# A change to a kernel

A Trainium2 kernel in Tile. Each change is traced through the code before it is run; then its result is given, and at the end why.

## The inputs

From the reference program:

~~~python
kernel_name = 'mk_decoder_postln_d4_seqx_r8_d1dc69'
~~~

The reference program's inputs, by name, type and shape:

~~~text
x: float32 [8, 128, 128]
ctx_1024: float32 [8, 128, 128]
mask_Bx1xSxS2_bk1: bool [8, 1, 128, 128]
L0_attn_Wk: float32 [128, 128]
L0_attn_Wv: float32 [128, 128]
L0_attn_Wr: float32 [128, 128]
L0_attn_time_decay: float32 [128]
L0_attn_time_first: float32 [128]
L0_xattn_gamma_media: float32 [128]
L0_xattn_beta_media: float32 [128]
L0_xattn_gamma_lat: float32 [128]
L0_xattn_beta_lat: float32 [128]
L0_xattn_Wq: float32 [128, 1024]
L0_xattn_bq: float32 [1024]
L0_xattn_Wkv: float32 [128, 2048]
L0_xattn_bkv: float32 [2048]
L0_xattn_Wo: float32 [1024, 128]
L0_xattn_bo: float32 [128]
L0_ffn_router_w: float32 [8, 128]
L0_ffn_w13: float32 [8, 128, 512]
L0_ffn_w2: float32 [8, 256, 128]
L1_attn_rot_w: float32 [3, 128]
L1_attn_scale: float32 [1]
L1_attn_bias: float32 []
L1_xattn_Wq: float32 [128, 128]
L1_xattn_bq: float32 [128]
L1_xattn_Wk: float32 [128, 128]
L1_xattn_bk: float32 [128]
L1_xattn_Wv: float32 [128, 128]
L1_xattn_bv: float32 [128]
L1_xattn_Wo: float32 [128, 128]
L1_xattn_bo: float32 [128]
L1_ffn_w_gate: float32 [384, 128]
L1_ffn_w_up: float32 [384, 128]
L1_ffn_w_down: float32 [128, 384]
L2_attn_mix_k: float32 [1, 1, 128]
L2_attn_mix_v: float32 [1, 1, 128]
L2_attn_mix_r: float32 [1, 1, 128]
L2_attn_W_key: float32 [128, 128]
L2_attn_W_value: float32 [128, 128]
L2_attn_W_receptance: float32 [128, 128]
L2_attn_W_output: float32 [128, 128]
L2_attn_time_decay: float32 [16]
L2_attn_time_first: float32 [16]
L2_xattn_wq: float32 [128, 128]
L2_xattn_bq: float32 [128]
L2_xattn_wk: float32 [128, 128]
L2_xattn_bk: float32 [128]
L2_xattn_wv: float32 [128, 128]
L2_xattn_bv: float32 [128]
L2_xattn_wo: float32 [128, 128]
L2_xattn_bo: float32 [128]
L2_ffn_ln1_w: float32 [128]
L2_ffn_ln2_w: float32 [128]
L2_ffn_wq: float32 [128, 128]
L2_ffn_wk: float32 [128, 64]
L2_ffn_wv: float32 [128, 64]
L2_ffn_wo: float32 [128, 128]
L2_ffn_router_w: float32 [128, 8]
L2_ffn_w_gate: float32 [8, 128, 448]
L2_ffn_w_up: float32 [8, 128, 448]
L2_ffn_w_down: float32 [8, 448, 128]
L3_attn_A_log: float32 [64]
L3_attn_WB: float32 [64, 128]
L3_attn_WC: float32 [128, 64]
L3_attn_D: float32 [128]
L3_attn_Wg: float32 [64, 128]
L3_attn_bg: float32 [64]
L3_attn_Wout: float32 [128, 128]
L3_attn_bout: float32 [128]
L3_attn_gamma: float32 [128]
L3_attn_beta: float32 [128]
L3_ffn_router_w: float32 [160, 128]
L3_ffn_expert_bias: float32 [160]
L3_ffn_w_gate: float32 [160, 64, 128]
L3_ffn_w_down: float32 [160, 128, 64]
L3_ffn_w_gate_shared: float32 [64, 128]
L3_ffn_w_down_shared: float32 [128, 64]
~~~

## The kernel

This version passes the check below. Parts that the changes do not touch are left out, as marked.

~~~python
from contextlib import ExitStack
import numpy as np
import concourse.bass as bass
import concourse.tile as tile
from concourse import bass_isa, mybir
from concourse._compat import with_exitstack
F32 = mybir.dt.float32
BF16 = mybir.dt.bfloat16
U8 = mybir.dt.uint8
U32 = mybir.dt.uint32
I32 = mybir.dt.int32
AF = mybir.ActivationFunctionType
ALU = mybir.AluOpType
AX = mybir.AxisListType
PSUM = bass.MemoryType.PSUM
DRAM = bass.MemoryType.DRAM
P = 128
B = 8
T = 128
D = 128
NT = B * T
NH = 16
HD = 8
FMAX = float(np.finfo(np.float32).max)
FMIN = float(np.finfo(np.float32).tiny)
ROUND = 12582912.0
MASKED = -3.0e38
SCALE0 = float(np.float32(P ** -0.5))
RSQRT8 = float(np.float32(1.0) / np.sqrt(np.float32(8.0)))
CONST = {}
_at = 0
for _name, _n in (
    ("ident", 128),
# ... lines 34 to 41 left out
    ("tidx", 128),
    ("ones", 128),
    ("below", 80),
    ("index", 1),
# ... lines 46 to 85 left out
for _name, _n in (
# ... lines 87 to 97 left out
    ("ebias", 160),
# ... lines 99 to 112 left out
for _name, _n in (
# ... lines 114 to 116 left out
    ("wb3", 64),
    ("wg3", 64),
    ("wc3", 128),
    ("rw3", 160),
    ("wgs", 64),
    ("wds", 128),
):
    MISC[_name] = (_at, _at + _n)
    _at += _n
NMISC = _at
E0, I0 = 8, 256
E2, M2 = 8, 448
CH8 = 4
LAG8 = 12
# ... lines 131 to 136 stand in the diff
def tile_decoder(
    ctx: ExitStack,
    tc: tile.TileContext,
    x_nat: bass.AP,
    x_T: bass.AP,
    ctx_nat: bass.AP,
    ctx_T: bass.AP,
    mask: bass.AP,
    consts: bass.AP,
    vecs: bass.AP,
    rows: bass.AP,
    squares: bass.AP,
    misc: bass.AP,
    w_q0: bass.AP,
    w_kv0: bass.AP,
    w_o0: bass.AP,
    w_moe0: bass.AP,
    w_quant: bass.AP,
    w_moe2: bass.AP,
    w_moe3: bass.AP,
    out: bass.AP,
):
    nc = tc.nc
    const = ctx.enter_context(tc.tile_pool(name="const", bufs=1))
    state = ctx.enter_context(tc.tile_pool(name="state", bufs=2))
    work = ctx.enter_context(tc.tile_pool(name="work", bufs=3))
# ... lines 163 to 168 stand in the diff
    def two_pools():
        nonlocal ps_mm, ps_sc
        ps_mm = banks.enter_context(tc.tile_pool(name="ps_mm", bufs=2, space=PSUM))
        ps_sc = banks.enter_context(tc.tile_pool(name="ps_sc", bufs=2, space=PSUM))
    ps_mm = ps_sc = None
    two_pools()
    dram = ctx.enter_context(tc.tile_pool(name="dram", bufs=1, space=DRAM))
    xT0 = state.tile([P, NT], F32, tag="xT", name="xT_in")
    nc.sync.dma_start(out=xT0, in_=x_T)
    sq_sb = const.tile([P, len(SQUARE), D], F32, name="sq_sb")
    nc.sync.dma_start(out=sq_sb[:, 0:3], in_=squares[:, 0:3])
    vec_sb = const.tile([P, NVEC], F32, name="vec_sb")
    nc.scalar.dma_start(out=vec_sb, in_=vecs)
    x0 = state.tile([P, B, D], F32, tag="x", name="x_in")
    nc.scalar.dma_start(out=x0, in_=x_nat)
    const_sb = const.tile([P, NCONST], F32, name="const_sb")
    nc.scalar.dma_start(out=const_sb, in_=consts)
    ctx_sb = const.tile([P, B, D], F32, name="ctx_sb")
    nc.sync.dma_start(out=ctx_sb, in_=ctx_nat)
    wq0_sb = stream.tile([P, 8, P], F32, tag="w", name="wq0_sb")
    nc.sync.dma_start(out=wq0_sb, in_=w_q0)
    wkv0_sb = stream.tile([P, 16, P], F32, tag="w", name="wkv0_sb")
    nc.sync.dma_start(out=wkv0_sb, in_=w_kv0)
    row_sb = const.tile([P, NROW], F32, name="row_sb")
    nc.scalar.dma_start(out=row_sb, in_=rows.partition_broadcast(P))
    wo0_sb = stream.tile([P, 8, D], F32, tag="w", name="wo0_sb")
    nc.sync.dma_start(out=wo0_sb, in_=w_o0)
    misc_sb = const.tile([P, NMISC], F32, name="misc_sb")
# ... lines 197 to 206 stand in the diff
        return const_sb[:, a:b]
    def vec(name, n=P, at=0, cols=1):
        a = VEC[name][0] + at
        return vec_sb[:n, a : a + cols]
    def row(name):
        a, b = ROW[name]
        return row_sb[:, a:b]
    def sq(name):
        return sq_sb[:, SQUARE.index(name), :]
    def msc(name, n=P):
# ... lines 217 to 223 stand in the diff
        return t
    eps5 = fill(1e-5, "eps5")
# ... lines 226 to 234 stand in the diff
    turn = [0]
    def copy(dst, src):
        turn[0] += 1
        if turn[0] % 2:
            nc.vector.tensor_copy(dst, src)
        else:
            nc.scalar.copy(dst, src)
    def mm(dst, lhsT, rhs, start=True, stop=True):
        nc.tensor.matmul(dst, lhsT, rhs, start=start, stop=stop)
    def half(ap, i):
        return ap[:, i * 512 : (i + 1) * 512]
    def tok(ap, b):
        return ap[:, b * T : (b + 1) * T]
    def spread(ap, n):
        return ap.unsqueeze(2).to_broadcast([ap.shape[0], ap.shape[1], n])
    def repeat(ap, n):
        return ap.unsqueeze(1).to_broadcast([ap.shape[0], n, ap.shape[1]])
    def project(lhsT, rhs, evac, m=P):
        for i in range(2):
            ps = ps_mm.tile([P, 512], F32, tag="mm", name="ps_proj")
            mm(ps[:m], lhsT, half(rhs, i))
            evac(i, ps[:m])
    def to_T(src, evac):
        ps = ps_tr.tile([P, 4, P], F32, tag="tr", name="ps_T")
        for i in range(4):
            nc.tensor.transpose(ps[:, i, :], src[:, i, :], ident)
        evac(ps)
    def root_inv(var, n, eps, tag):
# ... lines 263 to 265 left out
        nc.vector.reciprocal(r, sd)
        return r
    def normed(dst, src):
        mv = small.tile([P, 4, 2], F32, tag="ln_mv", name="ln_mv")
        for i in range(4):
            st = small.tile([P, 6], F32, tag="ln_st", name="ln_st")
            nc.vector.bn_stats(st, src[:, i, :])
            nc.vector.bn_aggr(mv[:, i, :], st)
        r = root_inv(mv[:, :, 1], 4, eps5, "ln")
        for i in range(4):
            nc.vector.tensor_scalar(
                dst[:, i, :], src[:, i, :], mv[:, i, 0:1], r[:, i : i + 1], ALU.subtract, ALU.mult
            )
    def rms_normed(dst, src):
        ms = small.tile([P, 4], F32, tag="rms_ms", name="rms_ms")
        for i in range(4):
            sqr = work.tile([P, D], F32, tag="rms_sq", name="rms_sq")
            nc.scalar.activation(sqr, src[:, i, :], AF.Square, accum_out=ms[:, i : i + 1])
# ... lines 284 to 286 left out
        for i in range(4):
            nc.vector.tensor_scalar_mul(dst[:, i, :], src[:, i, :], r[:, i : i + 1])
    def biased(x, name, biases=None):
        xb = work.tile([P, B, D], F32, tag="xb", name="xb", bufs=1)
        nc.gpsimd.tensor_tensor(xb, x, repeat(row(name) if biases is None else biases, B), ALU.add)
        return xb
    class Finish:
# ... lines 294 to 296 left out
            self.xT = None if last else state.tile([P, NT], F32, tag="xT", name="x_T")
        def norm(self, i, delta):
            part = slice(4 * i, 4 * i + 4)
            h = delta
            if self.resid is not None:
                h = work.tile([P, 4, D], F32, tag="fin_h", name="fin_h", bufs=2)
                nc.vector.tensor_tensor(h, delta, self.resid[:, part, :], ALU.add)
            normed(self.x[:, part, :], h)
            if self.last:
                nc.sync.dma_start(out=out[:, part, :], in_=self.x[:, part, :])
        def turn(self, i):
            if not self.last:
                to_T(
                    self.x[:, 4 * i : 4 * i + 4, :],
                    lambda ps: nc.scalar.copy(half(self.xT, i), ps.rearrange("p a b -> p (a b)")),
# ... lines 312 to 318 left out
    def mm_out(lhsT, rhs, i, n=P):
        ps = ps_out.tile([P, 4, D], F32, tag="out", name="ps_o")
        for j in range(4):
            mm(ps[:, j, :], tok(lhsT, 4 * i + j)[:n], rhs)
        return ps
    def softmax8(lg):
        mx = small.tile([P, B], F32, tag="g_mx", name="g_mx")
        nc.vector.tensor_reduce(mx, lg, AX.X, ALU.max)
        sh = small.tile([P, B, 8], F32, tag="g_sh", name="g_sh")
        nc.vector.tensor_tensor(sh, lg, spread(mx, 8), ALU.subtract)
# ... lines 329 to 331 left out
        nc.vector.tensor_reduce(sm, ex, AX.X, ALU.add)
        rs = small.tile([P, B], F32, tag="g_rs", name="g_rs")
        nc.vector.reciprocal(rs, sm)
        pr = small.tile([P, B, 8], F32, tag="g_pr", name="g_pr")
        nc.vector.tensor_tensor(pr, ex, spread(rs, 8), ALU.mult)
        return pr
    def top2(xt, rw, eps):
        lg = ps_out.tile([P, B, 8], F32, tag="out", name="ps_lg")
        for b in range(B):
            mm(lg[:, b, :], tok(xt, b), rw)
        pr = softmax8(lg)
        shape = [P, B, 8, 8]
        other = pr.unsqueeze(2).to_broadcast(shape)
        own = pr.unsqueeze(3).to_broadcast(shape)
        gt = work.tile(shape, F32, tag="g_gt", name="g_gt", bufs=1)
        nc.vector.tensor_tensor(gt, other, own, ALU.is_gt)
        eq = work.tile(shape, F32, tag="g_eq", name="g_eq", bufs=1)
        nc.vector.tensor_tensor(eq, other, own, ALU.is_equal)
        eqf = eq.rearrange("p b e j -> p b (e j)")
        nc.vector.tensor_tensor(eqf, eqf, repeat(cst("tri"), B), ALU.mult)
        nc.vector.tensor_tensor(gt, gt, eq, ALU.add)
        rank = small.tile([P, B, 8], F32, tag="g_rank", name="g_rank")
        nc.vector.tensor_reduce(rank, gt, AX.X, ALU.add)
        sel = small.tile([P, B, 8], F32, tag="g_sel", name="g_sel")
        nc.vector.scalar_tensor_tensor(sel, rank, 2.0, pr, ALU.is_lt, ALU.mult)
        sm = small.tile([P, B], F32, tag="g_sm", name="g_sm")
        nc.vector.tensor_reduce(sm, sel, AX.X, ALU.add)
# ... lines 359 to 361 left out
        nc.vector.reciprocal(rs, sm)
        w = small.tile([P, B, 8], F32, tag="g_w", name="g_w", bufs=1)
        nc.vector.tensor_tensor(w, sel, spread(rs, 8), ALU.mult)
        return w
    vaug = []
    def make_vaug():
        pool = before_l3.enter_context(tc.tile_pool(name="va", bufs=1))
        for j in range(4):
# ... lines 370 to 372 left out
            vaug.append(t)
    def attention16(pool, qT, kT, values, heads, hm, mask_of, done):
        oT = pool.tile([P, NT], F32, tag="at_oT", name="at_oT", bufs=1)
        banks.close()
        ps_s4 = banks.enter_context(tc.tile_pool(name="ps_s4", bufs=1, space=PSUM))
        ps, pT, avs, o, sh = {}, {}, {}, {}, {}
        def scores(b):
            kx = pool.tile([P, 4, T], F32, tag="kx", name="kx", bufs=2)
            nc.gpsimd.tensor_tensor(kx, repeat(tok(kT, b), 4), spread(cst(hm), T), ALU.mult)
            ps[b] = [ps_s4.tile([P, 2, 4, T], F32, tag=f"s4{k}", name="ps_s") for k in range(2)]
            mask = mask_of(b)
            if mask is not None:
                for g in range(4):
                    mm(ps[b][g // 2][:, g % 2], ident_bf, repeat(mask, 4), True, False)
            for g in range(4):
                rows = slice(32 * g, 32 * g + 32)
                mm(ps[b][g // 2][:, g % 2], tok(qT, b)[rows], kx[rows], mask is None, True)
        def shifted(b):
            sh[b] = [None, None]
            nmx = [None, None]
            for k in (1, 0):
# ... lines 394 to 396 left out
                nc.vector.tensor_reduce(nmx[k], flat, AX.X, ALU.max, negate=True)
# ... lines 398 to 402 left out
            nc.vector.tensor_tensor(
                sh[b][0].rearrange("p g i t -> p (g i) t"), flat, spread(nmx[0], T), ALU.add
            )
        def probs(b, g):
            p = pool.tile([P, 4, T], F32, tag="pT", name="at_pT", bufs=6)
            to_T(sh[b][g // 2][:, g % 2], lambda t: nc.scalar.activation(p, t, AF.Exp))
            pT[b, g] = p
        def outputs(b):
            av = ps_out.tile([P, 4, T], F32, tag="out", name="ps_av")
            for g in (2, 3, 0, 1):
                p = pT.pop((b, g))
# ... lines 414 to 417 left out
        def natural(b):
# ... lines 419 to 421 left out
            t = ps_out.tile([P, 4, P], F32, tag="out", name="ps_av")
            for i in range(4):
                nc.tensor.transpose(t[:, i, :], avs[b][:, i, :], ident)
            heads_of = t.rearrange("p g (i c) -> p (g i) c", c=32)
            nc.vector.reciprocal(rs, heads_of[:, :, HD])
            nc.vector.tensor_tensor(o[b // 4][:, b % 4], heads_of[:, :, 0:HD], spread(rs, HD), ALU.mult)
        def gathered(i):
            to_T(
                o[i].rearrange("p a h d -> p a (h d)"),
                lambda t: copy(half(oT, i), t.rearrange("p a b -> p (a b)")),
            )
        with tc.manual_schedule(engines={mybir.EngineType.PE}):
            scores(0)
            values(0)
            for b in range(B + 3):
# ... lines 437 to 444 left out
                if 1 < b <= B + 1:
                    natural(b - 2)
                if b < B:
                    probs(b, 2)
                    probs(b, 3)
                if b + 1 < B:
                    scores(b + 1)
                if b < B:
                    probs(b, 0)
                    probs(b, 1)
                if b in (5, 9):
                    gathered(b // 4 - 1)
                if b == 7:
                    done(0, oT, 1)
# ... lines 459 to 465 stand in the diff
        nc.vector.tensor_reduce(am, blocks, AX.X, ALU.max, apply_absolute_value=True)
        s = pool.tile([P, 36], F32, name="wq_s")
        nc.vector.tensor_scalar(s, am, 1.0 / 7.0, 1e-12, ALU.mult, ALU.max)
        r = pool.tile([P, 36], F32, name="wq_r")
        nc.vector.reciprocal(r, s)
        q = pool.tile([P, 36, 32], F32, name="wq_q")
        nc.vector.tensor_tensor(q, blocks, spread(r, 32), ALU.mult)
        nc.vector.tensor_scalar(q, q, ROUND, -ROUND, ALU.add, ALU.add)
        nc.vector.tensor_scalar(q, q, -8.0, 7.0, ALU.max, ALU.min)
        nc.vector.tensor_tensor(q, q, spread(s, 32), ALU.mult)
        qw = q.rearrange("p (a c) k -> p a (c k)", c=4)
        for g in range(3):
            ps = ps_tr.tile([P, 4, P], F32, tag="tr", name="ps_T")
            for i in range(3):
                nc.tensor.transpose(ps[:, i, :], qw[:, 3 * g + i, :], ident)
            copy(quantT[:, 3 * g : 3 * g + 3, :], ps[:, 0:3, :])
    def l0_attn(x, xT):
        with tc.tile_pool(name="l0a", bufs=1) as pool:
# ... lines 484 to 489 left out
            project(sq("L0r"), xT, lambda i, ps: nc.scalar.activation(half(r, i), ps, AF.Sigmoid))
            def scan(i, ps):
                for j in range(4):
                    nc.vector.tensor_tensor_scan(
                        tok(s, 4 * i + j),
                        nw.to_broadcast([P, T]),
                        tok(ps, j),
# ... lines 497 to 505 left out
    keep0 = early.enter_context(tc.tile_pool(name="l0k", bufs=1))
# ... lines 507 to 511 left out
    def fold_weights():
        with tc.tile_pool(name="l0p", bufs=1) as fold:
            for dst, lhs, rhs in ((qk0, wq0_sb, wkv0_sb), (vo0, wkv0_sb[:, 8:16], wo0_sb)):
                for g in range(2):
                    ps = ps_mm.tile([P, 4, P], F32, tag="mm", name="ps_w")
                    for j in range(4):
                        mm(ps[:, j, :], lhs[:, 4 * g + j, :], rhs[:, 4 * g + j, :])
                    if dst is qk0:
                        nc.scalar.activation(dst[:, 4 * g : 4 * g + 4, :], ps, AF.Copy, scale=SCALE0)
                    else:
                        nc.vector.tensor_copy(dst[:, 4 * g : 4 * g + 4, :], ps)
            both = tile_of(fold, "x0_bb", [P, 8])
            nc.vector.tensor_tensor(both, vec("bq0", cols=8), vec("bk0", cols=8), ALU.mult)
            ones = tile_of(fold, "x0_one", [P, P])
            nc.gpsimd.memset(ones, 1.0)
            ps = ps_sc.tile([P, 3, 8], F32, tag="sc", name="ps_b")
            for h in range(8):
                mm(ps[:, 0, h : h + 1], wkv0_sb[:, h, :], vec("bq0", at=h))
                mm(ps[:, 1, h : h + 1], wq0_sb[:, h, :], vec("bk0", at=h))
            mm(ps[:, 2, :], ones, both)
            nc.vector.tensor_scalar_mul(bias0, ps, SCALE0)
            ps = ps_out.tile([P, D], F32, tag="out", name="ps_r")
            for h in range(8):
                mm(ps, vec("bv0", at=h).to_broadcast([P, P]), wo0_sb[:, h, :], h == 0, h == 7)
            nc.vector.tensor_tensor(row0, ps, row("bo0"), ALU.add)
    def normed_side(side, src, names):
        for i in range(2):
            part = slice(4 * i, 4 * i + 4)
            n = work.tile([P, 4, D], F32, tag="x0_n", name="x0_n", bufs=2)
            normed(n, src[:, part, :])
            to_T(
                n,
                lambda ps: nc.vector.tensor_scalar(
                    kvT[:, part, side, :], ps, vec(names[0]), vec(names[1]), ALU.mult, ALU.add
                ),
            )
            nat = kv_nat[side][:, part, :]
            nc.gpsimd.tensor_tensor(nat, n, repeat(row(names[0]), 4), ALU.mult)
            nc.gpsimd.tensor_tensor(nat, nat, repeat(row(names[1]), 4), ALU.add)
    def l0_xattn(x, xT):
        normed_side(0, ctx_sb, ("g_media", "b_media"))
        fold_weights()
        xb = biased(x, None, row0)
        with tc.tile_pool(name="l0x", bufs=2) as pool:
            normed_side(1, x, ("g_lat", "b_lat"))
            cps = ps_out.tile([P, B, 8], F32, tag="out", name="ps_c")
# ... lines 558 to 560 left out
            nc.vector.tensor_tensor(cq, cps, repeat(bias0[:, 2, :], B), ALU.add)
            qs, pTs, oTs, sc, outs = {}, {}, {}, {}, {}
            f = Finish(xb)
            def queries(b):
                q = tile_of(pool, "x0_q", [P, 8, T], bufs=3)
                for g in range(2):
                    ps = ps_mm.tile([P, 4, T], F32, tag="mm", name="ps_q")
                    for j in range(4):
                        mm(ps[:, j, :], qk0[:, 4 * g + j, :], kvT[:, b, 1, :])
                    four = slice(4 * g, 4 * g + 4)
                    nc.vector.tensor_tensor(q[:, four, :], ps, spread(bias0[:, 0, four], T), ALU.add)
# ... lines 572 to 574 left out
                ps = ps_sc.tile([P, 2, 256], F32, tag="sc", name="ps_s")
# ... lines 576 to 578 left out
            def probs(u):
# ... lines 580 to 587 left out
                pr = tile_of(pool, "x0_p", [P, 2, 256], bufs=3)
# ... lines 589 to 597 left out
            def turned(u, pr):
                b, hp = divmod(u, 4)
                if hp == 0:
                    pTs[b] = tile_of(pool, "x0_pT", [P, 2, 8, T])
                to_T(
                    pr.rearrange("p j (s t) -> p (j s) t", s=2),
                    lambda t: copy(
                        pTs[b][:, :, 2 * hp : 2 * hp + 2, :].rearrange("p s j t -> p j s t"),
                        t.rearrange("p (j s) t -> p j s t", s=2),
                    ),
                )
            def gathered(b, g):
                if g == 0:
                    oTs[b] = tile_of(pool, "x0_oT", [P, 8, T])
                po = ps_mm.tile([P, 4, T], F32, tag="mm", name="ps_oT")
# ... lines 613 to 646 left out
    def experts8(pool, xt, acc, w, load, nk, ck):
        for e in range(8):
            gate, up, down = load(e)
            for i in range(2):
                hT = tile_of(pool, "e_h", [P, nk, 512])
                for c in range(nk):
                    pg = ps_mm.tile([P, 512], F32, tag="mm", name="ps_g")
                    mm(pg[:ck], gate[:, c * ck : (c + 1) * ck], half(xt, i))
                    pu = ps_sc.tile([P, 512], F32, tag="sc", name="ps_u")
# ... lines 656 to 659 left out
                po = ps_out.tile([P, 4, D], F32, tag="out", name="ps_o")
# ... lines 661 to 668 left out
    def packed8(pool, xt, rw, eps, weights, inter, name):
# ... lines 670 to 672 left out
        loaded, spans, hs, accs = {}, {}, {}, []
# ... lines 674 to 676 left out
                ps = ps_tr.tile([P, 4, P], F32, tag="tr", name="ps_T")
# ... lines 678 to 697 left out
        def up(k):
            c, i = divmod(k, 2)
            gate, up_, _ = chunk(c)
            pg = ps_mm.tile([P, 512], F32, tag="mm", name="ps_g")
            mm(pg, gate, half(xt, i))
            pu = ps_sc.tile([P, 512], F32, tag="sc", name="ps_u")
            mm(pu, up_, half(xt, i))
            g = tile_of(pool, "e_g", [P, 512], bufs=3)
            nc.scalar.activation(g, pg, AF.Silu)
            h = tile_of(pool, "e_h", [P, 512], bufs=LAG8 + 1)
            nc.vector.tensor_tensor(h, g, pu, ALU.mult)
            hs[k] = h
# ... lines 710 to 712 left out
        def down(k):
            c, i = divmod(k, 2)
            mm(acc[i], chunk(c)[2], hs.pop(k), c == 0, c == n - 1)
        with tc.manual_schedule(engines={mybir.EngineType.PE}):
            for k in range(2 * n + LAG8):
                if k == LAG8 - 3:
                    weights_out()
                if k == LAG8:
                    acc = [ps_out.tile([P, 512], F32, tag="out", name="ps_acc") for _ in range(2)]
# ... lines 722 to 731 left out
            ps = ps_tr.tile([P, 4, P], F32, tag="tr", name="ps_T")
# ... lines 733 to 736 left out
    def l0_ffn(x, xT):
        with tc.tile_pool(name="l0f", bufs=2) as pool:
            w = top2(xT, msc("rw0"), 1e-6)
            acc = tile_of(pool, "e_acc", [P, B, D], bufs=1)
# ... lines 741 to 751 left out
    def l1_attn(x, xT):
        with tc.tile_pool(name="l1a", bufs=2) as pool:
            def few(tag, n=3):
                return tile_of(pool, tag, [P, n], bufs=1)
            c_, s_ = vec("rot_c", cols=3), vec("rot_s", cols=3)
# ... lines 757 to 782 left out
            def delta(i):
                ps = ps_sc.tile([P, 4, T], F32, tag="sc", name="ps_s")
# ... lines 785 to 790 left out
                pr = tile_of(pool, "l1_p", [P, 4, T])
# ... lines 792 to 798 left out
                po = ps_out.tile([P, 4, D], F32, tag="out", name="ps_o")
# ... lines 800 to 814 left out
    def xattn16(x, xT, pre, bq, bk, bv, bo, mask_of):
        xb = biased(x, bo)
        with tc.tile_pool(name="xa" + pre, bufs=2) as pool:
# ... lines 818 to 847 left out
    def l1_ffn(x, xT):
        qmax = 32767.0
        with tc.tile_pool(name="l1f", bufs=1) as pool:
# ... lines 851 to 869 left out
            up, gate, sig = wide("q_up"), wide("q_gate"), wide("q_sig")
# ... lines 871 to 884 left out
            def delta(i):
                ps = ps_out.tile([P, 4, D], F32, tag="out", name="ps_o")
                for j in range(4):
                    for c in range(3):
                        at = c * NT + (4 * i + j) * T
# ... lines 890 to 892 left out
    def l2_attn(x, xT):
        with tc.tile_pool(name="l2a", bufs=1) as pool:
# ... lines 895 to 961 left out
    def l2_ffn(x, xT):
        with tc.tile_pool(name="l2x", bufs=1) as keep:
            x2 = tile_of(keep, "l2_x2", [P, B, D])
            def rms_T(pool, src, w, tag):
                dst = tile_of(pool, tag)
                for i in range(2):
                    n = tile_of(pool, "rms_n", [P, 4, D], bufs=2)
                    rms_normed(n, src[:, 4 * i : 4 * i + 4, :])
                    to_T(
                        n,
                        lambda ps: nc.scalar.activation(
                            half(dst, i), ps.rearrange("p a b -> p (a b)"), AF.Copy, scale=vec(w)
                        ),
                    )
                return dst
            with tc.tile_pool(name="l2at", bufs=1) as pool:
                hT = rms_T(pool, x, "ln1", "l2_hT")
                def turned(a, b, tag):
                    dst, sw = tile_of(pool, tag), tile_of(pool, "l2_sw")
                    def view(ap):
                        return ap.rearrange("p (b t) -> p b t", t=T)
                    project(
                        sq(b),
                        hT,
                        lambda i, ps: nc.vector.tensor_tensor(
                            view(half(sw, i)), view(ps), repeat(cst("sin"), 4), ALU.mult
                        ),
                    )
                    def rest(i, ps):
                        nc.vector.tensor_tensor(view(half(dst, i)), view(ps), repeat(cst("cos"), 4), ALU.mult)
                        nc.gpsimd.tensor_tensor(half(dst, i), half(dst, i), half(sw, i), ALU.add)
                    project(sq(a), hT, rest)
                    return dst
                qT, kT = turned("f2q", "f2qs", "l2_q"), turned("f2k", "f2ks", "l2_k")
                def values(i):
                    pv = ps_out.tile([P, 4, 64], F32, tag="out", name="ps_v")
                    for j in range(4):
                        mm(pv[:, j, :], tok(hT, 4 * i + j), msc("wv2"))
                    for j in range(4):
                        copy(vaug[j][:, 0:8, 0:HD], pv[:, j, :].rearrange("p (h d) -> p h d", d=HD))
                def done(i, oT, step):
                    if step == 0:
                        part = slice(4 * i, 4 * i + 4)
                        nc.vector.tensor_tensor(x2[:, part, :], mm_out(oT, sq("f2o"), i), x[:, part, :], ALU.add)
                attention16(pool, qT, kT, values, lambda h: h // 2, "hm4s", lambda b: causal_bf, done)
            with tc.tile_pool(name="l2m", bufs=2) as pool:
# ... lines 1008 to 1010 left out
                return finish(xx, packed8(pool, hT, msc("rw2"), 0.0, w_moe2, M2, "w2_d"))
    def l3_attn(x, xT):
        S = 64
        xb = biased(x, "bout")
        with tc.tile_pool(name="l3a", bufs=1) as pool:
            a = tile_of(pool, "l3_A", [S, 1])
            nc.scalar.activation(a, vec("a_log", S), AF.Exp)
            g, u, st = (tile_of(pool, t, [S, NT]) for t in ("l3_g", "l3_u", "l3_st"))
            project(
                msc("wg3"),
                xT,
                lambda i, ps: nc.scalar.activation(half(g, i), ps, AF.Sigmoid, bias=vec("bg", S)),
                S,
            )
            project(
                msc("wb3"),
# ... lines 1027 to 1030 left out
            for b in range(B):
                nc.vector.tensor_tensor_scan(
                    tok(st, b), a.to_broadcast([S, T]), tok(u, b), 0.0, ALU.mult, ALU.add
                )
            dx = tile_of(pool, "l3_dx", [P, B, D])
            nc.gpsimd.tensor_tensor(dx, x, repeat(row("d3"), B), ALU.mult)
            nc.gpsimd.tensor_tensor(dx, dx, x, ALU.add)
            hT = tile_of(pool, "l3_hT")
            for i in range(2):
                h = tile_of(pool, "l3_h", [P, 4, D], bufs=2)
                nc.vector.tensor_tensor(h, mm_out(st, msc("wc3", S), i, S), dx[:, 4 * i : 4 * i + 4, :], ALU.add)
                n = tile_of(pool, "l3_n", [P, 4, D], bufs=2)
                normed(n, h)
                to_T(
# ... lines 1045 to 1052 left out
                    ),
                )
            return finish(xb, lambda i: mm_out(hT, sq("a3o"), i))
    def l3_xattn(x, xT):
        with tc.tile_pool(name="l3x", bufs=2) as pool:
            def delta(i):
                ps = ps_mm.tile([P, 4, T], F32, tag="mm", name="ps_h")
                for j in range(4):
                    mm(ps[:, j, :], tok(ctxT_sb, 4 * i + j), tok(xT, 4 * i + j))
                aT = tile_of(pool, "l3_a", [P, 4, T])
                nc.scalar.activation(aT, ps, AF.Gelu_apprx_tanh)
                po = ps_out.tile([P, 4, D], F32, tag="out", name="ps_o")
                for j in range(4):
                    mm(po[:, j, :], aT[:, j, :], ctx_sb[:, 4 * i + j, :])
# ... lines 1067 to 1221 stand in the diff
            return f.x, f.xT
    def load_w3():
        pool = ctx.enter_context(tc.tile_pool(name="l3w", bufs=1))
        w = pool.tile([P, H3, 2, P], F32, name="w3")
        for c in range(0, H3, CH3):
            nc.sync.dma_start(out=w[:, c : c + CH3], in_=w_moe3[:, c : c + CH3])
        return w
    w3 = None
    layers = [
        l0_attn, l0_xattn, l0_ffn,
        l1_attn, l1_xattn, l1_ffn,
        l2_attn, l2_xattn, l2_ffn,
        l3_attn, l3_xattn, l3_ffn,
    ]
    x, xT = x0, xT0
    for layer in layers:
        if layer is l1_attn:
            make_vaug()
        x, xT = layer(x, xT)
        if layer is l0_xattn:
            early.close()
        if layer is l2_ffn:
            before_l3.close()
            w3 = load_w3()
def _constants():
    c = np.zeros((P, NCONST), np.float32)
    def put(name, a):
        lo, hi = CONST[name]
        c[:, lo:hi] = a
    i = np.arange(P)
    put("ident", np.eye(P))
    put("bones", i[:, None] // HD == i[None, :] // HD)
    j = np.zeros((P, P))
    j[i, i ^ 1] = np.where(i % 2 == 0, 1.0, -1.0)
    put("jsign", j)
    own = i[:, None] % 32 // HD == np.arange(4)[None, :]
    put("hm4", own)
    put("hm4s", own * RSQRT8)
    put("causal", np.where(i[None, :] <= i[:, None], 0.0, MASKED))
    inv = np.float32(1.0) / np.float32(10000.0) ** (np.arange(0, HD, 2, dtype=np.float32) / np.float32(HD))
    ang = (np.arange(T, dtype=np.float32)[:, None] * inv[None, :]).astype(np.float32)
    own = ang.T[i % 4]
    put("cos", np.cos(own))
    put("sin", np.where((i % HD < 4)[:, None], -np.sin(own), np.sin(own)))
    e = np.arange(8)
    put("tri", (e[None, :] < e[:, None]).reshape(1, 64))
    put("tidx", np.arange(T)[None, :])
    put("ones", 1.0)
    put("below", i[:, None] < np.arange(H3)[None, :])
    put("index", i[:, None])
    return c
def _packed(z):
# ... lines 1274 to 1282 left out
    def put(name, a):
        a = np.asarray(a)
        lo, hi = VEC[name]
        v[: a.shape[0], lo:hi] = a.reshape(a.shape[0], -1)
    rot = z["L1_attn_rot_w"].reshape(3, 64, 2)
    put("decay0", z["L0_attn_time_decay"])
# ... lines 1289 to 1294 left out
    ):
        put(n, z[k])
    put("bq0", z["L0_xattn_bq"].reshape(8, P).T)
    put("bk0", z["L0_xattn_bkv"][:1024].reshape(8, P).T)
    put("bv0", z["L0_xattn_bkv"][1024:].reshape(8, P).T)
    put("rot_c", np.repeat(rot[:, :, 0], 2, axis=1).T)
    put("rot_s", np.repeat(rot[:, :, 1], 2, axis=1).T)
    put("scale1", np.broadcast_to(z["L1_attn_scale"].reshape(1), (P,)))
    put("bias1", np.broadcast_to(z["L1_attn_bias"].reshape(1), (P,)))
    for n in ("mix_k", "mix_v", "mix_r"):
        put(n, z["L2_attn_" + n].reshape(P))
    put("decay2", np.repeat(z["L2_attn_time_decay"], HD))
    put("first2", np.repeat(z["L2_attn_time_first"], HD))
# ... lines 1308 to 1370 left out
    wg = z["L3_ffn_w_gate"].reshape(E3 * I3, D).T.reshape(D, H3, P)
    wd = z["L3_ffn_w_down"].transpose(0, 2, 1).reshape(H3, P, D).transpose(1, 0, 2)
    f["w_moe3"] = np.ascontiguousarray(np.stack([wg, wd], axis=2))
    return f
def kernel(**inputs):
# ... lines 1376 to 1380 left out
    for name, a in packed.items():
        a = np.ascontiguousarray(a)
        arrays[f"in_{name}_dram"] = a
        args.append(nc.dram_tensor(f"in_{name}_dram", a.shape, mybir.dt.from_np(a.dtype), kind="ExternalInput").ap())
    args.append(nc.dram_tensor("out_0_dram", (T, B, D), F32, kind="ExternalOutput").ap())
# ... lines 1386 to 1389 left out
~~~

## The check

Each version is built for the chip and then run in the instruction-level simulator with its race detector on. The run must end, and the outputs must be finite and agree with the reference within bounds. A version can fail by a data race, a semaphore race, a deadlock, NaN or inf, wrong values, a read of memory that it has not written, or a refusal by the build. The simulator fills memory that was never written with NaN and refuses most reads of bytes that still belong to an earlier tile. Tile gives a tile its slot at its first write; tiles of one tag take their slots in the order in which the code first writes them, while other ready work may be reordered; a deadlock over slots is found when the kernel is built.

## Change 1, to the kernel above

~~~diff
--- before.py
+++ after.py
@@ -131,6 +131,8 @@
 E3, I3 = 160, 64
 H3 = E3 // 2
 N3 = 32
+UP_BY = ((mybir.EngineType.Pool, 0, 6), (mybir.EngineType.DVE, 6, 8))
+DOWN_BY = ((mybir.EngineType.SP, 0, 5), (mybir.EngineType.Activation, 5, 8))
 CH3 = 8
 W0COLS = 2 * I0 + 2 * D
 @with_exitstack
@@ -163,6 +165,7 @@
     small = ctx.enter_context(tc.tile_pool(name="small", bufs=6))
     before_l3 = ctx.enter_context(ExitStack())
     stream = before_l3.enter_context(tc.tile_pool(name="stream", bufs=5))
+    mid = before_l3.enter_context(tc.tile_pool(name="mid", bufs=1))
     ps_tr = ctx.enter_context(tc.tile_pool(name="ps_tr", bufs=2, space=PSUM))
     ps_out = ctx.enter_context(tc.tile_pool(name="ps_out", bufs=2, space=PSUM))
     banks = ctx.enter_context(ExitStack())
@@ -197,10 +200,10 @@
     nc.sync.dma_start(out=misc_sb, in_=misc)
     ctxT_sb = const.tile([P, NT], F32, name="ctxT_sb")
     nc.sync.dma_start(out=ctxT_sb, in_=ctx_T)
-    quant_sb = const.tile([P, 9, P], F32, name="quant_sb")
+    quant_sb = mid.tile([P, 9, P], F32, name="quant_sb")
     nc.sync.dma_start(out=quant_sb, in_=w_quant)
     nc.sync.dma_start(out=sq_sb[:, 3:], in_=squares[:, 3:])
-    mask_sb = const.tile([P, B, T], U8, name="mask_sb")
+    mask_sb = mid.tile([P, B, T], U8, name="mask_sb")
     nc.sync.dma_start(out=mask_sb, in_=mask)
     def cst(name):
         a, b = CONST[name]
@@ -217,7 +220,9 @@
         a, b = MISC[name]
         return misc_sb[:n, a:b]
     ident = cst("ident")
-    ones3, below3, index3 = cst("ones"), cst("below")[:H3], cst("index")[:H3]
+    ones3, below3 = cst("ones"), cst("below")[:H3]
+    index16 = const.tile([H3, 1], BF16, name="index16")
+    nc.vector.tensor_copy(index16, cst("index")[:H3])
     def fill(value, name):
         t = const.tile([P, 1], F32, name=name)
         nc.vector.memset(t, value)
@@ -226,9 +231,9 @@
     eps6 = fill(1e-6, "eps6")
     ident_bf = const.tile([P, P], BF16, name="ident_bf")
     nc.vector.tensor_copy(ident_bf, ident)
-    causal_bf = const.tile([P, T], BF16, name="causal_bf")
+    causal_bf = mid.tile([P, T], BF16, name="causal_bf")
     nc.vector.tensor_copy(causal_bf, cst("causal"))
-    mask_bf = const.tile([P, B, T], BF16, name="mask_bf")
+    mask_bf = mid.tile([P, B, T], BF16, name="mask_bf")
     nc.gpsimd.tensor_scalar(mask_bf, mask_sb, -1e15, None, ALU.mult)
     def tile_of(pool, tag, shape=None, bufs=None):
         return pool.tile(shape or [P, NT], F32, tag=tag, name=tag, bufs=bufs)
@@ -459,7 +464,7 @@
             done(1, oT, 1)
         banks.close()
         two_pools()
-    quantT = const.tile([P, 9, P], F32, name="quantT")
+    quantT = mid.tile([P, 9, P], F32, name="quantT")
     with tc.tile_pool(name="wq", bufs=1) as pool:
         blocks = quant_sb.rearrange("p a (c k) -> p (a c) k", k=32)
         am = pool.tile([P, 36], F32, name="wq_am")
@@ -1067,155 +1072,204 @@
                 return po
             return finish(x, delta)
     def l3_ffn(x, xT):
+        pe, pool_, dve = mybir.EngineType.PE, mybir.EngineType.Pool, mybir.EngineType.DVE
+        act, sp = mybir.EngineType.Activation, mybir.EngineType.SP
         with tc.tile_pool(name="l3f", bufs=2) as pool:
-            cbT = tile_of(pool, "l3_cbT", [H3, 2, B, T], bufs=1)
-            m8 = tile_of(pool, "l3_m8", [P, B, 8], bufs=1)
-            sums, scales = (tile_of(pool, t, [P, B], bufs=1) for t in ("l3_sm", "l3_sc"))
+            def few(tag, shape, dtype=F32):
+                return pool.tile(shape, dtype, tag=tag, name=tag, bufs=1)
+            cbT = few("l3_cbT", [H3, 2, B, T])
+            lg, cb = few("l3_lg", [P, B, E3]), few("l3_cb", [P, B, 2, H3])
+            m8 = few("l3_m8", [P, B, 8])
+            sums = few("l3_sm", [P, B])
+            flag = few("l3_flag", [H3, 2, B])
+            acc = work.tile([P, B, D], F32, tag="xb", name="l3_acc", bufs=1)
             used = ps_mm.tile([H3, 2, B], F32, tag="mm", name="ps_used")
-            probs, cbs = [], []
+            hs = []
+            def logits(bs):
+                ps = ps_sc.tile([P, len(bs), E3], F32, tag="sc", name="ps_lg")
+                for k, b in enumerate(bs):
+                    mm(ps[:, k, :], tok(xT, b), msc("rw3"))
+                part = lg[:, bs[0] : bs[-1] + 1, :]
+                nc.vector.tensor_tensor(part, ps, repeat(row("ebias"), len(bs)), ALU.add)
+                nc.scalar.activation(part, part, AF.Sigmoid)
             def chosen(b):
-                ps = ps_out.tile([P, E3], F32, tag="out", name="ps_lg")
-                mm(ps, tok(xT, b), msc("rw3"), True, False)
-                mm(ps, ones3[0:1, :], row("ebias")[0:1, :], False, True)
-                pr = tile_of(pool, "l3_pr", [P, E3])
-                nc.scalar.activation(pr, ps, AF.Sigmoid)
-                nc.vector.max(m8[:, b, :], pr)
-                rest = tile_of(pool, "l3_rest", [P, E3])
-                nc.vector.match_replace(rest, m8[:, b, :], pr, -1.0)
-                nc.vector.tensor_reduce(sums[:, b : b + 1], m8[:, b, :], AX.X, ALU.add)
-                nc.vector.tensor_scalar(sums[:, b : b + 1], sums[:, b : b + 1], 1e-9, 0.4, ALU.add, ALU.mult)
-                nc.vector.reciprocal(scales[:, b : b + 1], sums[:, b : b + 1])
-                cb = tile_of(pool, "l3_cb", [P, 2, H3], bufs=2)
+                nc.vector.max(m8[:, b, :], lg[:, b, :])
+                rest = tile_of(pool, "l3_rest", [P, E3], bufs=1)
+                nc.vector.match_replace(rest, m8[:, b, :], lg[:, b, :], -1.0)
                 nc.vector.scalar_tensor_tensor(
-                    cb, rest.rearrange("p (e j) -> p j e", j=2), 0.0, pr.rearrange("p (e j) -> p j e", j=2),
-                    ALU.is_lt, ALU.mult,
+                    cb[:, b], rest.rearrange("p (e j) -> p j e", j=2), 0.0,
+                    lg[:, b, :].rearrange("p (e j) -> p j e", j=2), ALU.is_lt, ALU.mult,
                 )
-                nc.scalar.activation(cb, cb, AF.Copy, scale=scales[:, b : b + 1])
-                pt = ps_tr.tile([H3, 2, T], F32, tag="tr", name="ps_T")
                 for j in range(2):
-                    mm(used[:, j, b : b + 1], cb[:, j, :], ones3[:, 0:1])
-                    nc.tensor.transpose(pt[:, j, :], cb[:, j, :], ident)
-                copy(cbT[:, :, b, :], pt)
-            for b in range(B):
-                chosen(b)
-            def few(tag, shape):
-                return tile_of(pool, tag, shape, bufs=1)
-            flag = few("l3_flag", [H3, 2, B])
-            nc.vector.tensor_single_scalar(flag, used, 0.0, ALU.is_gt)
-            ranks = ps_sc.tile([P, 2, 2, B], F32, tag="sc", name="ps_rank")
-            mm(ranks[:H3, 0], below3, flag)
-            mm(ranks[:, 1], ones3[:H3, :], flag)
-            items = few("l3_items", [P, 4, B])
-            number, ends, starts = items[:, 0], items[:, 1], items[:, 2]
-            nc.vector.tensor_copy(items[:, 3], ranks[:, 1, 0])
-            nc.vector.tensor_tensor(number, items[:, 3], ranks[:, 1, 1], ALU.max)
-            nc.vector.tensor_scalar(number, number, 0.25, 0.375, ALU.mult, ALU.add)
-            nc.vector.tensor_scalar(number, number, ROUND, -ROUND, ALU.add, ALU.add)
-            nc.vector.tensor_tensor_scan(ends, ones3[:, 0:B], number, 0.0, ALU.mult, ALU.add)
-            nc.vector.tensor_tensor(starts, ends, number, ALU.subtract)
-            place = few("l3_place", [H3, 2, B])
-            nc.vector.scalar_tensor_tensor(
-                place, repeat(starts[:H3], 2), 4.0, ranks[:H3, 0], ALU.mult, ALU.add
-            )
-            nc.vector.scalar_tensor_tensor(place, place, 1.0, flag, ALU.add, ALU.mult)
-            total_i = pool.tile([1, 1], I32, tag="l3_total", name="l3_total", bufs=1)
-            nc.vector.tensor_copy(total_i, ends[0:1, B - 1 : B])
-            acc = work.tile([P, B, D], F32, tag="xb", name="l3_acc", bufs=1)
-            for i in range(2):
+                    mm(used[:, j, b : b + 1], cb[:, b, j, :], ones3[:, 0:1])
+            def scaled(i):
+                part = slice(4 * i, 4 * i + 4)
+                nc.vector.tensor_reduce(sums[:, part], m8[:, part, :], AX.X, ALU.add)
+                nc.vector.tensor_scalar(sums[:, part], sums[:, part], 1e-9, 0.4, ALU.add, ALU.mult)
+                nc.vector.reciprocal(sums[:, part], sums[:, part])
+                for b in range(4 * i, 4 * i + 4):
+                    nc.scalar.activation(cb[:, b], cb[:, b], AF.Copy, scale=sums[:, b : b + 1])
+            def by_expert(i):
+                for h in range(2):
+                    pt = ps_tr.tile([H3, 2, 2, T], F32, tag="tr", name="ps_T")
+                    for k in range(2):
+                        for j in range(2):
+                            nc.tensor.transpose(pt[:, j, k, :], cb[:, 4 * i + 2 * h + k, j, :], ident)
+                    nc.scalar.copy(cbT[:, :, 4 * i + 2 * h : 4 * i + 2 * h + 2, :], pt)
+            def shared_up(i):
                 ps = ps_mm.tile([P, 512], F32, tag="mm", name="ps_proj")
                 mm(ps[:64], msc("wgs"), half(xT, i))
-                hs = tile_of(pool, "l3_hs", [64, 512])
-                nc.scalar.activation(hs, ps[:64], AF.Silu)
+                hs.append(work.tile([64, 512], F32, tag=("g_gt", "g_eq")[i], name="l3_hs", bufs=1))
+                nc.scalar.activation(hs[i], ps[:64], AF.Silu)
+            def shared_down(i):
                 po = ps_out.tile([P, 4, D], F32, tag="out", name="ps_o")
                 for j in range(4):
-                    mm(po[:, j, :], tok(hs, j), msc("wds", 64))
+                    mm(po[:, j, :], tok(hs[i], j), msc("wds", 64))
                 part = slice(4 * i, 4 * i + 4)
                 nc.vector.tensor_tensor(acc[:, part, :], po, x[:, part, :], ALU.add)
-            halves = [
-                [work.tile([P, 4, T], F32, tag=t, name="l3_h", bufs=n) for t, n in tags]
-                for tags in ((("x0_n", 2), ("x0_n", 2)), (("g_gt", 1), ("g_eq", 1)))
-            ]
-            for i in range(2):
-                for j in range(2):
-                    nc.gpsimd.memset(halves[i][j], 0.0)
-            def round_of_items(k):
-                pairs = 4 * N3
-                hot = tile_of(pool, "l3_hot", [H3, 2, B, pairs], bufs=1)
+            def places():
+                nc.vector.tensor_single_scalar(flag, used, 0.0, ALU.is_gt)
+                ranks = ps_sc.tile([P, 2, 2, B], F32, tag="sc", name="ps_rank")
+                mm(ranks[:, 1], ones3[:H3, :], flag)
+                mm(ranks[:H3, 0], below3, flag)
+                number, ends, starts = (few("l3_" + t, [P, B]) for t in ("number", "ends", "starts"))
+                nc.vector.tensor_copy(starts, ranks[:, 1, 0])
+                nc.vector.tensor_tensor(number, starts, ranks[:, 1, 1], ALU.max)
+                nc.vector.tensor_scalar(number, number, 0.25, 0.375, ALU.mult, ALU.add)
+                nc.vector.tensor_scalar(number, number, ROUND, -ROUND, ALU.add, ALU.add)
+                nc.vector.tensor_tensor_scan(ends, ones3[:, 0:B], number, 0.0, ALU.mult, ALU.add)
+                nc.vector.tensor_tensor(starts, ends, number, ALU.subtract)
+                place = few("l3_place", [H3, 2, B])
+                nc.vector.scalar_tensor_tensor(
+                    place, repeat(starts[:H3], 2), 4.0, ranks[:H3, 0], ALU.mult, ALU.add
+                )
+                nc.vector.scalar_tensor_tensor(place, place, 1.0, flag, ALU.add, ALU.mult)
+                return ends, place
+            with tc.manual_schedule(engines={pe}):
+                logits((0, 1, 2))
+                logits((3, 4, 5))
+                logits((6, 7))
+                for b in range(B):
+                    chosen(b)
+                    if b == 3:
+                        scaled(0)
+                    if b == 4:
+                        by_expert(0)
+                ends, place = places()
+                scaled(1)
+                shared_up(0)
+                by_expert(1)
+            total_i = few("l3_total", [1, 1], I32)
+            nc.vector.tensor_copy(total_i, ends[0:1, B - 1 : B])
+            pairs = 4 * N3
+            def one_hot(dst, k):
                 for j in range(2):
                     nc.vector.scalar_tensor_tensor(
-                        hot[:, j], spread(place[:, j], pairs), float(-pairs * k - 1), repeat(cst("tidx")[:H3, 0:pairs], B),
-                        ALU.add, ALU.is_equal,
+                        dst[:, j], spread(place[:, j], pairs), float(-pairs * k - 1),
+                        repeat(cst("tidx")[:H3, 0:pairs], B), ALU.add, ALU.is_equal,
                     )
+            def round_of_items(k, shared):
+                hot16 = few("l3_hot16", [H3, 2, B, pairs], BF16)
+                one_hot(hot16, k)
                 lists = ps_sc.tile([1, pairs, 2], F32, tag="sc", name="ps_list")
                 for j in range(2):
                     for b in range(B):
-                        mm(lists[:, :, j], index3, hot[:, j, b, :], b == 0, b == B - 1)
-                experts = pool.tile([1, 2 * pairs], I32, tag="l3_exp", name="l3_exp", bufs=1)
+                        mm(lists[:, :, j], index16, hot16[:, j, b, :], b == 0, b == B - 1)
+                experts = few("l3_exp", [1, 2 * pairs], I32)
                 nc.vector.tensor_copy(experts, lists.rearrange("p a j -> p (a j)"))
-                later = tile_of(pool, "l3_later", [1, N3, B], bufs=1)
+                later = few("l3_later", [1, N3, B])
                 nc.vector.scalar_tensor_tensor(
                     later, spread(cst("tidx")[0:1, 0:N3], B), float(N3 * k), repeat(ends[0:1], N3), ALU.add, ALU.is_ge
                 )
-                seqs = tile_of(pool, "l3_seqf", [1, N3], bufs=1)
+                seqs = few("l3_seqf", [1, N3])
                 nc.vector.tensor_reduce(seqs, later, AX.X, ALU.add)
-                seq = pool.tile([1, N3], I32, tag="l3_seq", name="l3_seq", bufs=1)
+                seq = few("l3_seq", [1, N3], I32)
                 nc.vector.tensor_scalar_min(seq, seqs, float(B - 1))
+                hot = few("l3_hot", [H3, 2, B, pairs])
+                one_hot(hot, k)
+                if shared:
+                    shared_up(1)
+                    shared_down(0)
+                    shared_down(1)
                 ps = ps_mm.tile([P, pairs, 2], F32, tag="mm", name="ps_comb")
                 for j in range(2):
                     for b in range(B):
                         mm(ps[:, :, j], cbT[:, j, b, :], hot[:, j, b, :], b == 0, b == B - 1)
-                comb = tile_of(pool, "l3_comb", [P, 2 * pairs], bufs=1)
+                comb = few("l3_comb", [P, 2 * pairs])
                 nc.scalar.copy(comb, ps.rearrange("p a j -> p (a j)"))
-                def loaded(t, at, n, engines, top):
+                def loaded(t, at, n, engine, top):
                     return nc.values_load_multi_w_load_instructions(
-                        t[:, at : at + n], engines=engines, min_val=0, max_val=top,
+                        t[:, at : at + n], engines=[engine], min_val=0, max_val=top,
                         skip_runtime_bounds_check_because="sums of one-hot rows times indices in range",
                     )[1]
-                pe, pool_, dve = mybir.EngineType.PE, mybir.EngineType.Pool, mybir.EngineType.DVE
-                group, regs, gs = {}, {}, {}
-                def gate(o):
+                group, xis, wgs, wds, gs, hTs = {}, {}, {}, {}, {}, {}
+                def fetched(o):
                     if o % 8 == 0:
-                        group[o // 8] = loaded(seq, o, 8, [pool_, dve], B - 1)
+                        group[o // 8] = loaded(seq, o, 8, dve, B - 1)
                     b = group[o // 8][o % 8]
                     xi = tile_of(pool, "l3_xi", [P, T], bufs=3)
-                    nc.gpsimd.tensor_copy(xi, xT.rearrange("p (b t) -> p b t", t=T)[:, bass.ds(b, 1), :])
-                    regs[o] = loaded(experts, 8 * o, 8, [pe], H3 - 1)
+                    nc.vector.tensor_copy(xi, xT.rearrange("p (b t) -> p b t", t=T)[:, bass.ds(b, 1), :])
+                    wg = tile_of(pool, "l3_wg", [P, 8, I3], bufs=3)
+                    wd = tile_of(pool, "l3_wd", [P, 4, D], bufs=4)
+                    up_by, down_by = [], []
+                    for ways, by in ((UP_BY, up_by), (DOWN_BY, down_by)):
+                        for e, a, c in ways:
+                            vs = loaded(experts, 8 * o + a, c - a, e, H3 - 1)
+                            by.extend((e, c_, v) for c_, v in zip(range(a, c), vs))
+                    def put(e, dst, src):
+                        if e is sp:
+                            nc.sync.dma_start(out=dst, in_=src)
+                        elif e is act:
+                            nc.scalar.copy(dst, src)
+                        elif e is dve:
+                            nc.vector.tensor_copy(dst, src)
+                        else:
+                            nc.gpsimd.tensor_copy(dst, src)
+                    for e, c, v in up_by:
+                        put(e, wg[:, c : c + 1, :], w3[:, bass.ds(v, 1), 0, I3 * (c % 2) : I3 * (c % 2 + 1)])
+                    for e, c, v in down_by:
+                        rows_ = slice(I3 * (c % 2), I3 * (c % 2 + 1))
+                        put(e, wd[rows_, c // 2 : c // 2 + 1, :], w3[rows_, bass.ds(v, 1), 1, :])
+                    xis[o], wgs[o], wds[o] = xi, wg, wd
+                def up(o):
                     ps = ps_mm.tile([P, 8, I3], F32, tag="mm", name="ps_g")
-                    for c in range(8):
-                        mm(ps[:, c, :], xi, w3[:, bass.ds(regs[o][c], 1), 0, I3 * (c % 2) : I3 * (c % 2 + 1)])
-                    g = tile_of(pool, "l3_g", [P, 8, I3], bufs=3)
+                    mm(ps, xis.pop(o), wgs.pop(o))
+                    g = work.tile([P, 8, I3], F32, tag="fin_h", name="l3_g", bufs=2)
                     nc.scalar.activation(g, ps, AF.Silu)
                     nc.vector.tensor_tensor(g, g, spread(comb[:, 8 * o : 8 * o + 8], I3), ALU.mult)
                     gs[o] = g
                 def turned(o):
-                    h = halves[o % 2]
-                    def evac(t):
-                        nc.scalar.copy(h[0][0:I3], t[0:I3])
-                        nc.vector.tensor_copy(h[1][I3:P], t[I3:P])
-                    to_T(gs.pop(o).rearrange("p (a j) i -> p a (j i)", j=2), evac)
+                    h = work.tile([P, 4, T], F32, tag="x0_n", name="l3_h", bufs=2)
+                    to_T(gs.pop(o).rearrange("p (a j) i -> p a (j i)", j=2), lambda t: nc.scalar.copy(h, t))
+                    hTs[o] = h
                 def down(o):
                     po = ps_out.tile([P, D], F32, tag="out", name="ps_acc")
-                    for c in range(8):
-                        w = w3[:, bass.ds(regs[o][c], 1), 1, :]
-                        mm(po, halves[o % 2][c % 2][:, c // 2, :], w, c == 0, c == 7)
+                    h, wd = hTs.pop(o), wds.pop(o)
+                    for c in range(4):
+                        mm(po, h[:, c, :], wd[:, c, :], c == 0, c == 3)
                     a = acc[:, bass.ds(group[o // 8][o % 8], 1), :].rearrange("p b d -> p (b d)")
                     nc.vector.tensor_tensor(a, a, po, ALU.add)
-                with tc.manual_schedule(engines={pe, pool_, dve}):
-                    for o in range(N3 + 2):
-                        if o < N3:
-                            gate(o)
-                        if o > 1:
-                            down(o - 2)
-                        if 0 < o <= N3:
-                            turned(o - 1)
-            round_of_items(0)
+                fetched(0)
+                fetched(1)
+                for o in range(N3 + 2):
+                    if o < N3:
+                        up(o)
+                    if o > 1:
+                        down(o - 2)
+                    if o + 2 < N3:
+                        fetched(o + 2)
+                    if 0 < o <= N3:
+                        turned(o - 1)
+            with tc.manual_schedule(engines={pe, pool_, dve, act, sp}):
+                round_of_items(0, True)
             total = nc.values_load(
                 total_i, min_val=0, max_val=B * H3 // 4,
                 skip_runtime_bounds_check_because="a count of flags",
             )
             with tc.If(total > N3):
-                for k in range(1, -(-B * (H3 // 4) // N3)):
-                    round_of_items(k)
+                with tc.manual_schedule(engines={pe, pool_, dve, act, sp}):
+                    for k in range(1, -(-B * (H3 // 4) // N3)):
+                        round_of_items(k, False)
             f = Finish(None, last=True)
             for i in range(2):
                 f.norm(i, acc[:, 4 * i : 4 * i + 4, :])
~~~

### Trace

1. The diff, in order.
- Constants: `UP_BY` (Pool 0-5, DVE 6-7) and `DOWN_BY` (SP 0-4, Activation 5-7).
- Pool `mid` joins `before_l3`; `quant_sb`, `mask_sb`, `causal_bf`, `mask_bf` and `quantT` move from `const` to it.
- `index3` becomes BF16 `index16` [80,1].
- Selection is rewritten: `logits`, `chosen`, `scaled`, `by_expert`; `lg` and `cb` are whole tiles; the bias is added on DVE.
- The shared expert is split into `shared_up` and `shared_down`, with `hs` in tags `g_gt`/`g_eq`.
- `places` replaces the items tile.
- Rounds: `hot16` is added; weights are gathered into `wg` (3 slots) and `wd` (4 slots); `l3_g` uses tag `fin_h`, `h` uses `x0_n`; five engines run in manual order.

2. Do the `mid` tiles outlive their pool? `before_l3.close()` follows `l2_ffn`. `causal_bf` is read in `l2_ffn`, and `quantT` is filled before any layer. The printed l3 layers read `ctx_sb`, `ctxT_sb`, `misc_sb`, `const_sb` and rows, none of them moved. The mask readers are partly left out, but `mask_of` belongs to `attention16`, whose pools precede l3.

3. Space in l3. New pool bytes per partition: cbT 8192, lg 5120, cb 5120, m8 256, rest 640, small tiles about 290, hot16 4096, hot 8192, exp 1024, later 1024, seqf and seq 256, comb 1024, xi 1536, wg 3x2048 = 6144, wd 4x2048 = 8192: about 51.1 KB. The old pool: cbT 8192, hot 8192, g 6144, hs 4096, pr/rest/cb 3840, xi 1536, the rest about 3.9 KB: about 35.9 KB. Growth is about 15.2 KB. The move to `mid` returns 4608+1024+256+2048+4608 = 12544. Net growth is about 2.6 KB. `w3` is 81920. NROW, NMISC, SQUARE and the `small` tags are partly left out, so the total against about 208 KiB cannot be formed. This remains a risk without a finding.

4. `logits`: [P,3,160] F32 is 1920 bytes, inside one 2 KiB bank; the last call has two. Each matmul is a complete start/stop group on its own columns. The third tile of tag `sc` takes the first's slot after its DVE add, which depends on no later PE work. `repeat(row("ebias"), 3)` is [P,3,160], and `row_sb` is broadcast to every partition. Sigmoid in place gives the old scores, since the bias still precedes it.

5. `chosen(b)`: `cb[:, b]` is [P,2,80], matching `p j e`. `used` now counts unscaled `cb`; the test is only `is_gt 0`, and the later scale is positive, so the flags agree. At b=3 `scaled(0)` rewrites cb[0..3] in place. Could it land before the `used` matmuls read? Those matmuls are traced earlier, and Tile's tracking makes the write wait. At b=4 `by_expert(0)` transposes the scaled values, which are traced before it. Batches 4-7 are scaled by `scaled(1)` before `by_expert(1)`.

6. `scaled`: (sum+1e-9)*0.4, then the reciprocal in place, [P,4] from [P,4,8]. This is the old formula.

7. `by_expert`: `pt` [80,2,2,128] is 2048 bytes, one bank, and all four blocks are written. For i=1, h=1, k=1 the batch is 7, destination 6:8. Axes j,k match `cbT[:, :, 6:8, :]`.

8. PSUM slots: tr 2, out 2, mm 2, sc 2 make 8 banks. `used` takes one mm slot and `shared_up(0)` the other; `shared_up(1)` needs a third allocation, after `flag` has read `used`. `flag` waits only on eight `chosen` calls, all earlier on PE. No cycle.

9. `places`: `starts` first holds column j=0, `number` takes the max, and `starts` is overwritten after that read. `ranks[:, 1]` is written before `ranks[:H3, 0]`; a start clears bits, not data, as the Trainium skill's PSUM page says, so the finished group stays. `place` reads one PSUM operand.

10. BF16 lists: indices 0..79 and 0/1 are exact in BF16, and accumulation is FP32. Both operands are BF16. The 16 matmuls run j=0 to its end, then j=1, so no open group loses its bits. The 2 KiB bank holds 128x2x4 = 1024 bytes. `hot` F32 serves the weights in `cbT`.

11. `hs`: `shared_up(0)` writes `g_gt` and `shared_up(1)` writes `g_eq`, each [64,512], 2048 bytes, the size of the gating tiles. `shared_down(0)` and `(1)` follow both in round 0. `acc` halves 0:4 and 4:8 are therefore written before the first `down`. Rounds 1 and up pass False and append nothing.

12. Who loads which register? `group` goes to DVE, and both users, the `xi` copy and the `acc` add, are on DVE. Pool gets 6 values, DVE 2, SP 5, Activation 3, each used on its own engine in `put`. PE no longer needs the expert registers. SP and Activation can load from SBUF: the earlier `values_load(total_i)` names no engine set and feeds the `If`. The SP copy is SBUF to SBUF, with partitions from a fixed slice 0:64 or 64:128 and a register only on the free axis, legal by the Trainium skill's SBUF page on dim 0.

13. Are `wg` and `wd` complete? c=0..7 fills wg[:,0..7,:]. For wd, c=0 gives rows 0:64 of column 0, c=1 rows 64:128 of column 0, up to c=7 rows 64:128 of column 3. All bytes are written. Slot 8o+c has j=c%2, expert 2v+j, whose gate columns and down rows start at 64j. `turned` puts (j i) on partitions, so h[:,c//2] holds both experts and a full K=128 product sums them. The zeroed halves are no longer needed.

14. Slots in the loop. Trip 0: up(0), fetched(2); wg holds 0,1,2. Trip 1: up(1), fetched(3) takes wg(0), freed by up(0); wd holds 0..3; turned(0). Trip 2: up(2), down(0), fetched(4) takes wd(0), freed by down(0), already issued on PE. Trip 16: wd(18) takes wd(14)'s slot, freed by down(14). Trip 31: up(31), down(29), no fetch, turned(30). Trip 32: down(30), turned(31). Trip 33: down(31). `fin_h`: g(2) needs g(0), read by turned(0) in trip 1. `x0_n` holds at most two live.

15. Could manual order make a ring? In trip o ACT runs silu(o), then wd copies waiting for down(o-2). That needs h(o-2), copied by ACT in trip o-1, earlier. PE's down(o-2) precedes turned(o-1), whose g(o-1) was multiplied by DVE in trip o-1. DVE's mult waits on silu(o), its add on down(o-2), and its wg copy on up(o-1). For their slots, Pool waits on up(o-1) and SP on down(o-2). Every wait points backward.

16. Races: `wd` is written by ACT and SP DMA to disjoint rows and columns. The Trainium skill's DMA page demands the full completion count before a dependent use; Tile generates all the waits, and the down matmul waits on both producers. `w3` is only read. The `acc` update stays in DVE order with Tile's wait.

17. Weighing: no semantic fault was met. The riskiest new access is the SP copy into a reused `wd` slot, closed by down(o-2) being issued before fetched(o+2) with four slots. The residual doubt is the 2.6 KB growth and builder handling of register-addressed SP copies. The forecast is a pass.

Verdict before the run: it passes the check (chance of passing: 77 in 100).

### Result

The version passed the check.

## Why change 1 passed

A near version deadlocked:

~~~text
DeadlockException: Deadlock detected!
Tile l3_wd_6451 (needed by I-6501, InstTensorCopy from kernel.py::1223) is waiting for a slot of tag 'l3_wd' (without tag= or offset=, a tile's tag is its name) of pool 'l3f' (bufs=3); all of that tag's slots are held by l3_wd_6273, l3_wd_6329, l3_wd_6390.
Tile l3_wg_6666 (needed by I-6704, InstTensorCopy from kernel.py::1227) is waiting for a slot of tag 'l3_wg' (without tag= or offset=, a tile's tag is its name) of pool 'l3f' (bufs=3); all of that tag's slots are held by l3_wg_6450, l3_wg_6518, l3_wg_6592.
If the tiles on a line above must be live at the same time, raise bufs= for their tag or give some of them another tag.
[cut]
~~~

From that version to this one:

~~~diff
--- before.py
+++ after.py
@@ -1095,5 +1095,5 @@
             def chosen(b):
                 nc.vector.max(m8[:, b, :], lg[:, b, :])
-                rest = tile_of(pool, "l3_rest", [P, E3])
+                rest = tile_of(pool, "l3_rest", [P, E3], bufs=1)
                 nc.vector.match_replace(rest, m8[:, b, :], lg[:, b, :], -1.0)
                 nc.vector.scalar_tensor_tensor(
@@ -1211,5 +1211,5 @@
                     nc.vector.tensor_copy(xi, xT.rearrange("p (b t) -> p b t", t=T)[:, bass.ds(b, 1), :])
                     wg = tile_of(pool, "l3_wg", [P, 8, I3], bufs=3)
-                    wd = tile_of(pool, "l3_wd", [P, 4, D], bufs=3)
+                    wd = tile_of(pool, "l3_wd", [P, 4, D], bufs=4)
                     up_by, down_by = [], []
                     for ways, by in ((UP_BY, up_by), (DOWN_BY, down_by)):
@@ -1255,8 +1255,8 @@
                     if o < N3:
                         up(o)
+                    if o > 1:
+                        down(o - 2)
                     if o + 2 < N3:
                         fetched(o + 2)
-                    if o > 1:
-                        down(o - 2)
                     if 0 < o <= N3:
                         turned(o - 1)
~~~

The weak point was the reuse of `wd` under manual order. `fetched(3)` in trip 1 stands before `turned(0)`, and Activation carries both part of the `wd` fill (`DOWN_BY`) and `nc.scalar.copy(h, t)`. `bufs=4` gives tile 3 a free slot. From trip 2, `fetched(4)` needs `down(0)`, whose h(0) was copied in trip 1 and which now stands before the fetch.

With three slots, tile 3 needs `down(0)` from trip 2. `down(0)` needs h(0), but Activation's copy of it stands behind its own blocked `wd` copy: a ring. The message fits: `l3_wd_6451` waits on three holders, by the numbering tiles 0, 1 and 2. The `l3_wg` line is a consequence: PE stops at `down(0)`, so up(3) never frees `l3_wg_6450`. The tile-to-trip mapping is likely, read from id order.

The reorder alone would leave this ring, since `down(0)` is still in trip 2; `bufs=4` with the old order was not run. The single `rest` buffer only saves 640 bytes. The deciding rule, that a reused slot waits for its last reader while listed engines keep written order, comes from the code's `manual_schedule` and the message.

On a chip. No chip run of this version is shown, and a pass in the simulator leaves that open.

The trace in hindsight. Steps 14 and 15 decided it: step 14 counted wd holding 0..3 in trip 1, and step 15 followed Activation's order against `down(o-2)` and the earlier h copy. Step 3 could not form the space total because of left-out lines, and step 2 inferred the mask readers partly from left-out lines; the pass settles the fit and the builder's acceptance of register-addressed SP copies. Step 17 named the reused `wd` slot as the riskiest access, which is where the near version deadlocked, though it stressed the SP copy while the ring runs through Activation.

To carry over. When a prefetch is moved into a manually ordered loop, count the buffers against the trip that frees the oldest one, and check whether the filling engine must later perform a copy on which that release depends.
